# A change to a kernel

A Trainium2 kernel in raw Bass. Each change is traced through the code before it is run; then its result is given, and at the end why.

## The inputs

The reference program's inputs, by name, type and shape:

~~~text
x: float32 [8, 128, 256]
ctx_2048: float32 [8, 128, 256]
g_xattn: float32 [2]
g_ffn: float32 [2]
L0_xattn_ssm_kernel: float32 [16, 256]
L0_xattn_D: float32 [16]
L0_ffn_base_W: float32 [256, 256]
L0_ffn_router_W: float32 [32, 256]
L0_ffn_A: float32 [64, 256]
L0_ffn_B: float32 [256, 64]
L0_ffn_biases: float32 [64]
L1_xattn_wq: float32 [256, 256]
L1_xattn_bq: float32 [256]
L1_xattn_wkv: float32 [512, 256]
L1_xattn_bkv: float32 [512]
L1_xattn_wp: float32 [256, 256]
L1_xattn_bp: float32 [256]
L1_ffn_gate: float32 [8, 256]
L1_ffn_expert_bias: float32 [8]
L1_ffn_w1: float32 [8, 128, 256]
L1_ffn_w2: float32 [8, 256, 128]
L1_ffn_w3: float32 [8, 128, 256]
L1_ffn_shared_w1: float32 [128, 256]
L1_ffn_shared_w2: float32 [256, 128]
L1_ffn_shared_w3: float32 [128, 256]
~~~

## The kernel

This version passes the check below. Parts that the changes do not touch are left out, as marked.

~~~python
from contextlib import ExitStack
import concourse.bass as bass
from concourse import mybir
F32 = mybir.dt.float32
BF16 = mybir.dt.bfloat16
ALU = mybir.AluOpType
ACT = mybir.ActivationFunctionType
AX = mybir.AxisListType
P = 128
VW = 32
NB = 8
DM = 256
NH0, HD0 = 16, 8
NL = DM // P
NH1, HD1 = 16, 16
NR, RP, TOPK = 64, 2, 8
NE, HID = 8, 128
GT = 4
NG = NB // GT
EPS = 1e-5
QMAX = 127.0
SMIN = 1e-8
LORA = TOPK * 16.0 / TOPK
ROUND = 1.5 * 2.0 ** 23
GONE = -3.0e38
# ... lines 26 to 31 stand in the diff
EB_AT = BP_AT + DM
G_AT = EB_AT + NE
ROWS = G_AT + 4
class Steps:
    def __init__(self, eng, sem):
        self.eng, self.sem, self.n = eng, sem, 0
    def mark(self, ins):
        ins.then_inc(self.sem, 1)
        self.n += 1
    def wait(self):
        self.eng.wait_ge(self.sem, self.n)
def build(nc, x, ctxr, kern, consts, rows, cols, wff, bt, wkv, wqp, gate, w1, w3, w2, sw1, sw3, sw2, out):
    with ExitStack() as ctx:
        def sb(name, shape, dt=F32):
            return ctx.enter_context(nc.sbuf_tensor(name, shape, dt))
        def sem(name):
            return ctx.enter_context(nc.semaphore(name))
        PS = ctx.enter_context(nc.psum_tensor("PS", [P, 8, 512], F32))
        X = sb("X", [P, NB, DM])
        CT = sb("CT", [P, NL, NB, P])
        T_R = sb("T_R", [P, NH0 * 2 * P])
        R1 = sb("R1", [P, 12560])
        R2 = sb("R2", [P, 16384])
# ... lines 55 to 64 left out
        IDB = sb("IDB", [P, P], BF16)
# ... lines 66 to 71 left out
        RS = sb("RS", [P, NB])
# ... lines 73 to 80 left out
        I = CON[:, 0:P]
# ... lines 82 to 86 left out
        def carve(region, at=0):
            at = [at]
            def take(n, dt=F32):
                a = at[0]
                words = n if dt is F32 else n // 2
                at[0] += words
                v = region[:, a:a + words]
                return v if dt is F32 else v.bitcast(dt)
            return take
        t = carve(T_R)
# ... lines 97 to 109 left out
        t = carve(R1)
        KT = t(NB * 2 * P).rearrange("p (c b m) -> p c b m", b=NB, c=2)
        V = t(NB * NH1 * VW).rearrange("p (b h d) -> p b h d", b=NB, h=NH1)
        W1 = t(NL * NE * HID, BF16).rearrange("p (k e n) -> p k e n", k=NL, e=NE)
        W3 = t(NL * NE * HID, BF16).rearrange("p (k e n) -> p k e n", k=NL, e=NE)
        W2 = t(NE * DM, BF16).rearrange("p (e n) -> p e n", e=NE)
        SW1 = t(NL * HID).rearrange("p (k n) -> p k n", k=NL)
        SW3 = t(NL * HID).rearrange("p (k n) -> p k n", k=NL)
        SW2 = t(DM)
        GW = t(NL * NE).rearrange("p (k n) -> p k n", k=NL)
        HST = t(512)
        XPB = t(NB * DM).rearrange("p (b d) -> p b d", b=NB)
        Z0 = XPB
        t = carve(R3)
        WQI = t(4 * DM, BF16).rearrange("p (w k n) -> p w k n", w=2, k=NL)
        WQT = t(4 * DM).rearrange("p (a n) -> p a n", a=4)
        WQB = t(4 * DM, BF16).rearrange("p (a n) -> p a n", a=4)
        DG = t(2 * P).rearrange("p (a n) -> p a n", a=2)
        t = carve(R2)
        AZ = t(2 * DM).rearrange("p (a d) -> p a d", a=2)
        AT_ = t(2 * DM).rearrange("p (a d) -> p a d", a=2)
        AQ = t(2 * DM, BF16).rearrange("p (a d) -> p a d", a=2)
        AQT = t(2 * DM, BF16).rearrange("p (a k n) -> p a k n", a=2, k=NL)
        AQH = t(2 * DM).rearrange("p (a c n) -> p a c n", a=2, c=2)
        O = t(2 * DM).rearrange("p (a d) -> p a d", a=2)
        OT_ = t(2 * DM).rearrange("p (a d) -> p a d", a=2)
        OQ = t(2 * DM, BF16).rearrange("p (a d) -> p a d", a=2)
        OQT = t(2 * DM, BF16).rearrange("p (a k n) -> p a k n", a=2, k=NL)
        KBD = t(2 * 4 * P).rearrange("p (a c s m) -> p a c s m", a=2, c=2, s=2)
# ... lines 139 to 151 stand in the diff
        HT = t(2 * 512, BF16).rearrange("p (a n) -> p a n", a=2)
        AM, AS, AR = SM[:, 0:8], SM[:, 8:16], SM[:, 16:24]
        OM, OS, OR = SM[:, 24:32], SM[:, 32:40], SM[:, 40:48]
        MX1 = SM[:, 48:48 + 32].rearrange("p (a k) -> p a k", a=2)
        RO = SM[:, 80:80 + 32].rearrange("p (a k) -> p a k", a=2)
        take = carve(SM, 112)
        GE, GE1, GS, GM = (take(GT * NE).rearrange("p (b n) -> p b n", b=GT) for _ in range(4))
        GR, GL = (take(GT * NS).rearrange("p (b n) -> p b n", b=GT) for _ in range(2))
        GG = take(NB * NE).rearrange("p (b n) -> p b n", b=NB)
        L = {n: sem("ld_" + n) for n in ("x0", "x1", "kern", "lag", "g", "ctx", "k0", "k1", "k2", "k3", "con", "row", "col", "wff", "bt", "wkv",
                                         "wqp", "gate", "w1", "w3", "w2", "sw1", "sw3", "sw2")}
        ln0 = sem("ln0")
        gates = sem("gates")
        tanh = sem("tanh")
        rstd0 = sem("rstd0")
        z0 = sem("z0")
        nmr = sem("nmr")
        qtr = sem("qtr")
        qt = sem("qt")
        lag0 = sem("lag0")
        toep = sem("toep")
        wcast = sem("wcast")
# ... lines 174 to 220 left out
        a_s, a_mx, a_sub, a_et, a_ex, a_pv = (sem(n) for n in (
            "a_s",
            "a_mx",
            "a_sub",
            "a_et",
            "a_ex",
            "a_pv"))
        o_pe, o_nt = sem("o_pe"), sem("o_nt")
        o_n, o_q, o_tr, o_ev, o_mm, o_y, x3 = (sem(n) for n in (
            "o_n",
            "o_q",
            "o_tr",
            "o_ev",
            "o_mm",
            "o_y",
            "x3"))
        o_sc = sem("o_sc")
        y_d, x3_d = sem("y_d"), sem("x3_d")
        m_ln, m_rs, m_z, m_tr, m_zt, m_gl, m_ge, m_gt = (sem(n) for n in (
            "m_ln",
            "m_rs",
            "m_z",
            "m_tr",
            "m_zt",
            "m_gl",
            "m_ge",
            "m_gt"))
        e_xb, e_tr, e_td, e_h, e_si, e_ht, e_acc = (sem(n) for n in (
            "e_xb",
            "e_tr",
            "e_td",
            "e_h",
# ... lines 253 to 259 stand in the diff
        FOLD0 = 2
        FRT = 8
        AZT = 5
        ONT = 6
        LATE = 3
        MGT = 2 * GT + 4
        block = ctx.enter_context(nc.Block())
        AB = NL * NB
        CTH = CT[:, :, :, :].rearrange("p a b n -> p (a b) n")
        QTH = QT[:, :, :, :].rearrange("p a b n -> p (a b) n")
        def dve_has(h):
            return h % 4 == 0
        def upper(eng, h):
            k = CTH[:, :, HD0 * h:HD0 * h + HD0]
            return eng.tensor_tensor(KV[:, h % RING, :, 0:32].rearrange("p c (i j) -> p c i j", i=4),
                                     k[:, :, 0:4].unsqueeze(3).to_broadcast([P, AB, 4, 8]),
                                     k.unsqueeze(2).to_broadcast([P, AB, 4, 8]), ALU.mult)
        def lower(eng, h):
            k = CTH[:, :, HD0 * h + 4:HD0 * h + 8]
            return eng.tensor_tensor(KV[:, h % RING, :, 32:48].rearrange("p c (i j) -> p c i j", i=4),
                                     k.unsqueeze(3).to_broadcast([P, AB, 4, 4]),
                                     k.unsqueeze(2).to_broadcast([P, AB, 4, 4]), ALU.mult)
        def f_bank(b):
            return 5 if b == NB - 1 else 2 + b % 2
        def a_bank(b):
            return 4 if b < 2 else 6
        def o_bank(b):
            return 6 if b < NB - LATE else (b - NB + LATE) % 2
        def acc(g, j):
            return PS[:, ((0, 1), (6, 0))[g][j // 2], DM * (j % 2):DM * (j % 2) + DM]
        GE_AT = 3
        TC = [0, 2, 4, 10, NH0]
        PLAIN = 2
        UNITS = NG * (NE + 1)
        HALF = DM
        def gates_done(g):
# ... lines 296 to 301 stand in the diff
                lo, hi = TC[n], TC[n + 1]
                sp.dma_start(T[:, lo:hi, :], bass.AP(src.tensor, lo * 384, [[1, P], [384, hi - lo], [1, 2 * P]])
                             ).then_inc(L["k%d" % n], 16)
            def rows_in(n):
                sp.dma_start(X[:, GT * n:GT * n + GT, :], x[:, GT * n:GT * n + GT, :]).then_inc(L["x%d" % n], 16)
            rows_in(0)
            sp.dma_start(CT[:, :, :, :], ctxr).then_inc(L["ctx"], 16)
            rows_in(1)
            lags(0, kern)
            sp.dma_start(WKV[:, :, :], wkv).then_inc(L["wkv"], 16)
            sp.wait_ge(L["lag"], 16)
            lags(1, lagged)
            lags(2, lagged)
            lags(3, lagged)
            sp.dma_start(WFF[:, :, :], wff).then_inc(L["wff"], 16)
            sp.dma_start(BT[:, :], bt).then_inc(L["bt"], 16)
            sp.dma_start(WST[:, 0, :].rearrange("p (k e n) -> p k e n", k=NL, e=NE), w1).then_inc(L["w1"], 16)
            sp.dma_start(WST[:, 1, :].rearrange("p (k e n) -> p k e n", k=NL, e=NE), w3).then_inc(L["w3"], 16)
            sp.wait_ge(wcast, 1)
            sp.dma_start(WST[:, 0, :].rearrange("p (e n) -> p e n", e=NE), w2).then_inc(L["w2"], 16)
# ... lines 322 to 330 stand in the diff
            nc.gpsimd.memset(ONES[:, :], 1.0).then_inc(ones_s, 1)
            nc.gpsimd.memset(EPSC[:, :], EPS).then_inc(ones_s, 1)
            nc.gpsimd.memset(GL[:, :, :], FULL).then_inc(ones_s, 1)
            pool.wait_ge(L["kern"], 16)
            nc.gpsimd.tensor_tensor(KP[:, P - 1:P], KP[:, P - 1:P], KP[:, 383:384], ALU.add).then_inc(lag0, 1)
            pool.wait_ge(L["ctx"], 16)
            for h in range(NH0):
                if not dve_has(h):
                    if h >= RING:
                        pool.wait_ge(conv, h - RING + 1)
                    if h == 3:
                        pool.wait_ge(nmr, 2)
                    upper(nc.gpsimd, h).then_inc(kv_p, 1)
                    lower(nc.gpsimd, h).then_inc(kv_p, 1)
            pool.wait_ge(conv, NH0)
            nc.gpsimd.memset(V[:, :, :, 16:17], 1.0).then_inc(v_ones, 1)
            nc.gpsimd.memset(V[:, :, :, 17:VW], 0.0).then_inc(v_ones, 1)
            def bias_values(b):
                pool.wait_ge(vev, b + 1)
                v = V[:, b, :, 0:HD1]
                nc.gpsimd.tensor_tensor(v, v, ROW[:, BV_AT:BV_AT + DM].rearrange("p (h d) -> p h d", h=NH1), ALU.add
                                        ).then_inc(v_b, 1)
            def block_keys(b):
                if b == 0:
                    pool.wait_ge(kev, 2)
                if b == GT:
                    pool.wait_ge(kev, 2 * NG)
                if b == 2:
                    pool.wait_ge(a_s0, 2)
                elif b > 2:
                    pool.wait_ge(a_s, b - 2)
                for c in range(2):
                    nc.gpsimd.tensor_tensor(KBD[:, b % 2, c], KT[:, c, b, :].unsqueeze(1).to_broadcast([P, 2, P]),
                                            MASK.unsqueeze(2).to_broadcast([P, 2, P]), ALU.mult).then_inc(kbd, 1)
            def bias_rows(b):
                pool.wait_ge(x2, b + 1)
                nc.gpsimd.tensor_tensor(XPB[:, b, :], X[:, b, :], BPG[:, :], ALU.add).then_inc(xpb, 1)
            def finish(b):
                pool.wait_ge(o_y, b + 1)
                nc.gpsimd.tensor_tensor(Y[:, b % 2, :], Y[:, b % 2, :], SWPB[:, :], ALU.mult).then_inc(o_sc, 1)
                pool.wait_ge(o_sc, b + 1)
                nc.gpsimd.tensor_tensor(X[:, b, :], Y[:, b % 2, :], XPB[:, b, :], ALU.add).then_inc(x3, 1)
# ... lines 373 to 383 stand in the diff
                pair = PR[:, :, :, :, :].rearrange("p (a b) i h j -> p b a (i h j)", a=NL)[:, b]
                nc.gpsimd.tensor_tensor(pair[:, :, 0:512], pair[:, :, 0:512], pair[:, :, 512:1024], ALU.add
                                        ).then_inc(fold, 1)
            fold_sums(FOLD0)
            bias_values(0)
            fold_sums(FOLD0 + 1)
            for b in range(1, NB - 2):
                bias_values(b)
                if b + FOLD0 + 1 < NB:
                    fold_sums(b + FOLD0 + 1)
            pool.wait_ge(prep, PREP)
            pool.wait_ge(isum, NB)
            block_keys(0)
            bias_values(NB - 2)
            bias_values(NB - 1)
            block_keys(1)
            for b in range(NB - 2):
                bias_rows(b)
            pool.wait_ge(v_dg, 3)
            for b in range(2, NB):
                block_keys(b)
                if b < 4:
# ... lines 406 to 412 left out
            for u in range(2, NG * NE):
                expert_rows(u)
        @block.scalar
        def _(act):
# ... lines 417 to 423 left out
            def rstd(sem_in, count, lo, hi, done, base):
# ... lines 425 to 428 left out
                nc.scalar.activation(RS[:, lo:hi], LNV[:, lo:hi], ACT.Exp, scale=-0.5).then_inc(done, 1)
            for n in range(2):
                rstd(ln0, NB * (n + 1), GT * n, GT * n + GT, rstd0, 2 * n)
                if n == 1:
                    act.wait_ge(L["row"], 16)
                    nc.scalar.activation(TG[:, :], ROW[:, G_AT:G_AT + 4], ACT.Exp, scale=2.0).then_inc(gates, 1)
                act.wait_ge(nmr, n + 1)
                for b in range(GT * n, GT * n + GT):
                    nc.scalar.activation(Z0[:, b, :], X[:, b, :], ACT.Identity, bias=NMR[:, b:b + 1],
                                         scale=RS[:, b:b + 1]).then_inc(z0, 1)
# ... lines 439 to 445 left out
            for c in range(4):
                act.wait_ge(prep, 3 + 3 * (c + 1))
                nc.scalar.activation(WQB[:, c, :], WQT[:, c, :], ACT.Copy, bias=-ROUND).then_inc(wq_b, 1)
# ... lines 449 to 451 left out
            def keys_out(u):
                g, c = divmod(u, 2)
                act.wait_ge(ktr, u + 1)
                nc.scalar.activation(KT[:, c, GT * g:GT * g + GT, :],
                                     PS[:, 4, :].rearrange("p (b m) -> p b m", b=GT),
# ... lines 457 to 470 left out
            def f_exp(b):
                act.wait_ge(f_mm, b + 1)
                nc.scalar.activation(FE[:, b % 2, :], PS[:, 6 + b % 2, 0:32], ACT.Exp, scale=-1.0
                                     ).then_inc(f_ex, 1)
            def f_mev(b):
                act.wait_ge(f_mt, b + 1)
                nc.scalar.activation(FMT[0:NR, b % 2, :], PS[0:NR, f_bank(b), 0:P], ACT.Copy, scale=LORA
# ... lines 478 to 480 left out
            def a_zq_(b):
                act.wait_ge(a_z, AZT * (b + 1))
                nc.scalar.activation(AQ[:, b % 2, :], AT_[:, b % 2, :], ACT.Copy, bias=-ROUND).then_inc(a_zq, 1)
# ... lines 484 to 488 left out
            def a_q0_(b):
                act.wait_ge(a_mm, b + 1)
                nc.scalar.activation(Q0[:, b % 2, :], PS[:, a_bank(b), P:P + DM], ACT.Copy, scale=AS[:, b:b + 1]
                                     ).then_inc(a_q0, 1)
            def a_q_(b):
                act.wait_ge(a_qt, b + 1)
                for c in range(2):
                    nc.scalar.activation(AQH[:, b % 2, c, :], PS[:, a_bank(b), P * c:P * c + P], ACT.Identity,
                                         bias=COL[:, c:c + 1], scale=WS[:, c:c + 1]).then_inc(a_q, 1)
            def a_exp(b, k):
                act.wait_ge(a_et, 4 * b + k + 1)
# ... lines 500 to 505 left out
            def o_q_(b):
                act.wait_ge(o_n, ONT * (b + 1))
                nc.scalar.activation(OQ[:, b % 2, :], OT_[:, b % 2, :], ACT.Copy, bias=-ROUND).then_inc(o_q, 1)
            def o_y_(b):
# ... lines 510 to 514 left out
                nc.scalar.activation(Y[:, b % 2, :], PS[:, o_bank(b), P:P + DM], ACT.Copy, scale=OS[:, b:b + 1]
# ... lines 516 to 523 left out
            def m_zt_(b):
                act.wait_ge(m_tr, b + 1)
                nc.scalar.copy(MZT[:, b // GT, :, P * (b % GT):P * (b % GT) + P],
                               PS[:, 6, 0:DM].rearrange("p (k n) -> p k n", k=NL)).then_inc(m_zt, 1)
            def m_ge_(g):
                act.wait_ge(m_gl, g + 1)
                if g >= 1:
                    act.wait_ge(m_gt, gates_done(g - 1))
                logits = PS[:, 6, 0:GT * NE].rearrange("p (b n) -> p b n", b=GT)
                if g == 0:
                    nc.scalar.activation(GE[:, :, :], logits, ACT.Exp, scale=-1.0).then_inc(m_ge, 1)
                else:
                    nc.scalar.activation(GE[:, :, :], logits, ACT.Tanh, scale=0.5).then_inc(m_ge, 1)
# ... lines 537 to 571 left out
                if s + 2 < NB:
                    a_q0_(s + 2)
                if s >= 1:
                    a_exp(s - 1, 1)
                if s + 2 < NB:
                    a_q_(s + 2)
                if 1 <= s < NB - 3:
                    a_rstd(s + 3)
                if s >= 1:
                    a_exp(s - 1, 2)
                    a_exp(s - 1, 3)
                if s >= 3:
                    o_ev_(s - 3)
                if s + 3 < NB:
                    a_zq_(s + 3)
                if s >= 3:
                    o_y_(s - 3)
                if s >= 1:
                    o_pe_(s - 1)
                if s >= 5:
                    m_zt_(s - 5)
            def last_rows(u):
# ... lines 594 to 602 stand in the diff
                if v >= 2:
                    act.wait_ge(e_ht, v - 1)
                nc.scalar.activation(HS[:, v % 2, :], PS[:, 2 + 2 * (v % 2), :], ACT.Silu).then_inc(e_si, 1)
            a_exp(NB - 1, 0)
            o_q_(NB - 3)
            a_exp(NB - 1, 1)
            m_rstd(NB - 5)
            a_exp(NB - 1, 2)
            o_ev_(NB - 3)
            a_exp(NB - 1, 3)
            m_zt_(NB - 5)
            o_y_(NB - 3)
            o_pe_(NB - 1)
            o_q_(NB - 2)
            m_rstd(NB - 4)
            o_ev_(NB - 2)
            m_ge_(0)
            o_y_(NB - 2)
            m_zt_(NB - 4)
            o_q_(NB - 1)
            m_rstd(NB - 3)
# ... lines 624 to 642 stand in the diff
            for n in range(2):
                at = slice(HALF * n, HALF * n + HALF)
                nc.scalar.activation(HS[:, v % 2, at], PS[:, 2 + 2 * (v % 2), at], ACT.Silu).then_inc(last_si, 1)
        @block.vector
        def _(dve):
            V_ = nc.vector
            st = Steps(dve, ln0)
            def head_products(h):
                if h >= RING:
                    dve.wait_ge(conv, h - RING + 1)
                upper(V_, h).then_inc(kv_d, 1)
                lower(V_, h).then_inc(kv_d, 1)
            def toeplitz(h):
                if h in TC:
                    dve.wait_ge(L["k%d" % TC.index(h)], 16)
                V_.scalar_tensor_tensor(T[:, h, 0:P], J, ROW[:, D_AT + h:D_AT + h + 1], T[:, h, 0:P],
                                        ALU.mult, ALU.add).then_inc(toep, 1)
            def q_out(b):
                dve.wait_ge(qtr, b + 1)
                V_.tensor_scalar(QT[:, :, b, :], PS[:, 4 + b % 4, 0:DM].rearrange("p (a n) -> p a n", a=NL),
                                 TG[:, 0:1], None, ALU.mult).then_inc(qt, 1)
            def units_of(h):
# ... lines 665 to 667 left out
                at = 2 * (h % 3)
                C = PS[:, at:at + 2, :].rearrange("p a (b c) -> p (a b) c", b=NB)
# ... lines 670 to 672 left out
                V_.tensor_tensor(PR[:, :, 0:4, h, :], CU, q[:, :, 0:4].unsqueeze(3).to_broadcast([P, AB, 4, 8]),
                                 ALU.mult).then_inc(prod, 1)
                V_.tensor_tensor(PR[:, :, 4:8, h, 0:4], CU[:, :, :, 4:8].rearrange("p c j i -> p c i j"), q1, ALU.mult
                                 ).then_inc(prod, 1)
                V_.tensor_tensor(PR[:, :, 4:8, h, 4:8], C[:, :, 32:48].rearrange("p c (i j) -> p c i j", i=4), q1,
                                 ALU.mult).then_inc(prod, 1)
            def stats(n):
                dve.wait_ge(L["x%d" % n], 16)
                for b in range(GT * n, GT * n + GT):
                    st.mark(V_.bn_stats(ST6[:, b, :], X[:, b, :]))
                st.wait()
                for b in range(GT * n, GT * n + GT):
                    st.mark(V_.bn_aggr(MV[:, b, :], ST6[:, b, :]))
            def shifts(n):
                dve.wait_ge(rstd0, 2 * n + 2)
                half = slice(GT * n, GT * n + GT)
                V_.scalar_tensor_tensor(NMR[:, half], MV[:, half, 0:1].rearrange("p a b -> p (a b)"), -1.0,
                                        RS[:, half], ALU.mult, ALU.mult).then_inc(nmr, 1)
# ... lines 691 to 706 left out
            s_tg.mark(V_.tensor_scalar(TG[:, :], TG[:, :], -2.0, 1.0, ALU.mult, ALU.add))
# ... lines 708 to 713 left out
            def scales(c):
                pr.wait()
                pr.mark(V_.tensor_scalar(WS[:, c:c + 1], WR[:, c:c + 1], 1.0 / QMAX, SMIN, ALU.mult, ALU.max))
# ... lines 717 to 719 left out
                pr.mark(V_.tensor_scalar(WQT[:, c, :], WQP[:, c, :], WR[:, c:c + 1], ROUND, ALU.mult, ALU.add))
            for h in range(NH0):
# ... lines 722 to 724 left out
                if h == 5:
                    pr.mark(V_.tensor_copy(IDB[:, :], I))
                    pr.mark(V_.tensor_scalar(BPG[:, :], ROW[:, BP_AT:BP_AT + DM], TG[:, 1:2], None, ALU.mult))
# ... lines 728 to 732 left out
                if h == 12:
                    assert pr.n == PREP
                    for c in range(2):
                        st_dg.mark(V_.tensor_scalar(DG[:, c, :], I, WS[:, 2 + c:3 + c], None, ALU.mult))
            dve.wait_ge(swp, 1)
            st_dg.mark(V_.tensor_scalar(SWPB[:, :], PS[:, 7, 0:DM], TG[:, 1:2], None, ALU.mult))
# ... lines 739 to 749 left out
            def f_rows(b):
# ... lines 751 to 753 left out
                V_.tensor_scalar(FZ[:, b % 2, :], X[:, b, :], MV[:, b, 0:1], RS[:, b:b + 1], ALU.subtract, ALU.mult
                                 ).then_inc(f_z, 1)
            def f_route(b, k):
# ... lines 757 to 771 left out
                elif k == 5:
                    s.mark(V_.scalar_tensor_tensor(FSP[:, a, :], FR[:, a, :], GONE, FL[:, a, :], ALU.is_equal,
                                                   ALU.mult, accum_out=FSUM[:, a:a + 1]))
                elif k == 6:
                    s.mark(V_.reciprocal(FRS[:, a:a + 1], FSUM[:, a:a + 1]))
                else:
                    s.mark(V_.scalar_tensor_tensor(FMG[:, a, :], PS[:, 6 + a, 32:96], FRS[:, a:a + 1],
                                                   FSP[:, a, :], ALU.mult, ALU.mult))
            def f_out(b):
                dve.wait_ge(f_lo, b + 1)
                V_.scalar_tensor_tensor(X[:, b, :], PS[:, 6 + b % 2, 96:352], TG[:, 2:3], X[:, b, :], ALU.mult,
                                        ALU.add).then_inc(x2, 1)
            s_al, s_az, s_on = Steps(dve, a_ln), Steps(dve, a_z), Steps(dve, o_n)
# ... lines 785 to 791 left out
            def a_quant(b, k):
                a, s = b % 2, s_az
                s.wait()
                if k == 0:
                    dve.wait_ge(a_rs, 2 * (b + 1))
                    s.mark(V_.tensor_scalar(AZ[:, a, :], X[:, b, :], MV[:, b, 0:1], RS[:, b:b + 1],
                                            ALU.subtract, ALU.mult))
                elif k == 1:
                    s.mark(V_.tensor_reduce(AM[:, b:b + 1], AZ[:, a, :], AX.X, ALU.max, apply_absolute_value=True))
                elif k == 2:
                    s.mark(V_.tensor_scalar(AS[:, b:b + 1], AM[:, b:b + 1], 1.0 / QMAX, SMIN, ALU.mult, ALU.max))
                elif k == 3:
                    s.mark(V_.reciprocal(AR[:, b:b + 1], AS[:, b:b + 1]))
                else:
                    if b >= 2:
                        dve.wait_ge(a_zq, b - 1)
                    s.mark(V_.tensor_scalar(AT_[:, a, :], AZ[:, a, :], AR[:, b:b + 1], ROUND, ALU.mult, ALU.add))
# ... lines 809 to 816 left out
            def a_subtract(b, c):
                a, ks = b % 2, slice(8 * c, 8 * c + 8)
                dve.wait_ge(a_mx, 2 * b + c + 1)
                if b >= 2:
                    dve.wait_ge(a_et, 4 * (b - 2) + 2 * c + 2)
                V_.tensor_tensor(SS[:, a, ks, :], S4[:, ks, :], MX1[:, a, ks].unsqueeze(2).to_broadcast([P, 8, P]),
                                 ALU.subtract).then_inc(a_sub, 1)
            def o_norm(b, k):
# ... lines 825 to 830 left out
                elif k == 1:
                    s.mark(V_.tensor_tensor(O[:, a, :].rearrange("p (h d) -> p h d", h=NH1), o[:, :, 0:16],
                                            RO[:, a, :].unsqueeze(2).to_broadcast([P, NH1, HD1]), ALU.mult))
                elif k == 2:
                    s.mark(V_.tensor_reduce(OM[:, b:b + 1], O[:, a, :], AX.X, ALU.max, apply_absolute_value=True))
                elif k == 3:
                    s.mark(V_.tensor_scalar(OS[:, b:b + 1], OM[:, b:b + 1], 1.0 / QMAX, SMIN, ALU.mult, ALU.max))
                elif k == 4:
                    s.mark(V_.reciprocal(OR[:, b:b + 1], OS[:, b:b + 1]))
                else:
                    if b >= 2:
                        dve.wait_ge(o_q, b - 1)
                    s.mark(V_.tensor_scalar(OT_[:, a, :], O[:, a, :], OR[:, b:b + 1], ROUND, ALU.mult, ALU.add))
            s_ml, s_mg = Steps(dve, m_ln), Steps(dve, m_gt)
# ... lines 845 to 854 left out
            def m_rows(b):
                dve.wait_ge(m_rs, 2 * (b + 1))
                V_.tensor_scalar(MX[:, b, :], X[:, b, :], MV[:, b, 0:1], RS[:, b:b + 1], ALU.subtract, ALU.mult
                                 ).then_inc(m_z, 1)
            def m_gates(g, k):
                s = s_mg
                s.wait()
                if k == 0 and g == 1:
                    dve.wait_ge(m_ge, g + 1)
                    s.mark(V_.tensor_scalar(GS[:, :, :], GE[:, :, :], 0.5, 0.5, ALU.mult, ALU.add))
# ... lines 865 to 871 left out
                elif k == 2:
                    s.mark(V_.tensor_tensor(GL[:, :, 0:NE], GS[:, :, :],
                                            ROW[:, EB_AT:EB_AT + NE].unsqueeze(1).to_broadcast([P, GT, NE]), ALU.add))
                elif k == 3:
                    for j in range(GT):
                        s.mark(V_.max(GM[:, j, :], GL[:, j, :]))
                elif k == 4:
                    for j in range(GT):
                        s.mark(V_.match_replace(GR[:, j, :], GM[:, j, :], GL[:, j, :], GONE))
                else:
                    s.mark(V_.scalar_tensor_tensor(GG[:, GT * g:GT * g + GT, :], GR[:, :, 0:NE], GONE, GS[:, :, :],
                                                   ALU.is_equal, ALU.mult))
# ... lines 884 to 948 left out
                    o_norm(s - 2, 3)
                if new:
                    a_quant(s + 3, 0)
                if norm:
                    o_norm(s - 2, 4)
                if new:
                    a_quant(s + 3, 1)
                if norm:
                    o_norm(s - 2, 5)
                if new:
                    a_quant(s + 3, 2)
                if moe:
                    m_stats(s - 4, 0)
                if new:
                    a_quant(s + 3, 3)
                if moe:
                    m_stats(s - 4, 1)
                if new:
                    a_quant(s + 3, 4)
            def finish(b):
                dve.wait_ge(o_y, b + 1)
                V_.tensor_tensor(Y[:, b % 2, :], Y[:, b % 2, :], SWPB[:, :], ALU.mult).then_inc(y_d, 1)
# ... lines 971 to 980 stand in the diff
            o_norm(NB - 2, 1)
            m_stats(NB - 4, 0)
            o_norm(NB - 2, 2)
            m_stats(NB - 4, 1)
            for k in range(3, 6):
                o_norm(NB - 2, k)
            finish(NB - 3)
            o_norm(NB - 1, 0)
            m_rows(NB - 4)
            o_norm(NB - 1, 1)
            m_stats(NB - 3, 0)
            o_norm(NB - 1, 2)
            m_stats(NB - 3, 1)
            for k in range(3, 6):
                o_norm(NB - 1, k)
            finish(NB - 2)
            m_stats(NB - 2, 0)
            m_gates(0, 0)
            m_gates(0, 1)
            m_stats(NB - 2, 1)
            m_gates(0, 2)
            m_gates(0, 3)
# ... lines 1003 to 1018 stand in the diff
                    for n in range(2):
                        at = slice(HALF * n, HALF * n + HALF)
                        dve.wait_ge(last_si, n + 1)
                        V_.tensor_tensor(HT[:, v % 2, at], HS[:, v % 2, at], PS[:, 3 + 2 * (v % 2), at], ALU.mult
                                         ).then_inc(last_ht, 1)
                    for j in range(GT):
                        b = GT * g + j
                        dve.wait_ge(last_acc, j // 2 + 1)
                        V_.scalar_tensor_tensor(X[:, b, :], acc(g, j), TG[:, 3:4], X[:, b, :], ALU.mult, ALU.add
                                                ).then_inc(x4, 1)
                    break
                dve.wait_ge(e_si, v + 1)
                if v >= 2:
                    dve.wait_ge(e_acc, v - 1)
                dst = HT[:, v % 2, :] if e >= 1 else HST
                V_.tensor_tensor(dst, HS[:, v % 2, :], PS[:, 3 + 2 * (v % 2), :], ALU.mult).then_inc(e_ht, 1)
# ... lines 1035 to 1040 stand in the diff
                    for j in range(GT):
                        b = GT * g + j
                        V_.scalar_tensor_tensor(X[:, b, :], acc(g, j),
                                                TG[:, 3:4], X[:, b, :], ALU.mult, ALU.add).then_inc(x4, 1)
        @block.tensor
        def _(pe):
            M = nc.tensor.matmul
            TR = nc.tensor.transpose
            def q_transposes(bs):
                for b in bs:
                    pe.wait_ge(z0, b + 1)
                    if b >= 4:
                        pe.wait_ge(qt, b - 3)
                    for a in range(NL):
                        ins = TR(PS[:, 4 + b % 4, P * a:P * a + P], Z0[:, b, P * a:P * a + P], I)
                    ins.then_inc(qtr, 1)
            def convolve(h):
                if h < PLAIN:
                    pe.wait_ge(toep, h + 1)
                elif h in TC:
                    pe.wait_ge(L["k%d" % TC.index(h)], 16)
                if dve_has(h):
                    pe.wait_ge(kv_d, 2 * (h // 4 + 1))
# ... lines 1064 to 1070 left out
                at = 2 * (h % 3)
                one, two = (PS[:, k, :].rearrange("p (b c) -> p b c", b=NB)[:, :, 0:48] for k in (at, at + 1))
# ... lines 1073 to 1076 left out
            q_transposes(range(GT))
            convolve(0)
            q_transposes(range(GT, NB))
# ... lines 1080 to 1082 left out
            def keys(u, k):
                g, c = divmod(u, 2)
# ... lines 1085 to 1089 left out
                ins = M(PS[:, 4, :], WKV[:, k, P * c:P * c + P],
                        CT[:, k, GT * g:GT * g + GT, :], start=(k == 0), stop=(k == NL - 1))
# ... lines 1092 to 1102 left out
            for w in range(2):
                for k in range(NL):
                    for c in range(2):
                        at = ((w * NL + k) * 2 + c) * 64
                        ins = TR(PS[:, 6, at:at + 64].bitcast(BF16), WQB[:, 2 * w + c, P * k:P * k + P], IDB[:, :])
# ... lines 1108 to 1127 left out
            def f_transpose(b):
# ... lines 1129 to 1133 left out
                for k in range(NL):
                    ins = TR(PS[:, f_bank(b), P * k:P * k + P], FZ[:, b % 2, P * k:P * k + P], I)
# ... lines 1136 to 1148 left out
            def f_mid_t(b):
                pe.wait_ge(f_rt, FRT * (b + 1))
                TR(PS[0:NR, f_bank(b), 0:P], FMG[:, b % 2, :], I).then_inc(f_mt, 1)
# ... lines 1152 to 1157 left out
            def chain_free(s):
# ... lines 1159 to 1168 left out
                else:
                    pe.wait_ge(kev, 2 * NG)
            def a_transpose(b):
                pe.wait_ge(a_zq, b + 1)
                chain_free(b - 2)
                for k in range(NL):
                    at = 64 * k
                    ins = TR(PS[:, a_bank(b), at:at + 64].bitcast(BF16), AQ[:, b % 2, P * k:P * k + P], IDB[:, :])
# ... lines 1177 to 1183 left out
            def a_q_transpose(b):
                pe.wait_ge(a_q0, b + 1)
                for c in range(2):
                    ins = TR(PS[:, a_bank(b), P * c:P * c + P], Q0[:, b % 2, P * c:P * c + P], I)
# ... lines 1188 to 1210 left out
            def a_turn(b, k):
# ... lines 1212 to 1216 left out
                for h in range(4):
                    ins = TR(PS[:, 4 + k % 2, P * h:P * h + P], SS[:, b % 2, 4 * k + h, :], I)
                ins.then_inc(a_et, 1)
            def place(h):
                return 4 * (h % 8 // 2) + 2 * (h // 8) + h % 2
            def a_values(b, k):
                if b >= 1 and k == 0:
                    pe.wait_ge(o_n, ONT * (b - 1) + 2)
# ... lines 1225 to 1233 left out
            def o_rows(b):
                pe.wait_ge(o_pe, b + 1)
                for k in range(4):
                    ins = TR(PS[:, 7, P * k:P * k + P], OTS[:, b % 2, P * k:P * k + P], I)
                ins.then_inc(o_nt, 1)
            def o_transpose(b):
# ... lines 1240 to 1248 left out
                for k in range(NL):
                    at = 64 * k
                    ins = TR(PS[:, o_bank(b), at:at + 64].bitcast(BF16), OQ[:, b % 2, P * k:P * k + P], IDB[:, :])
# ... lines 1252 to 1290 left out
            def m_transpose(b):
# ... lines 1292 to 1294 left out
                elif b == GT:
# ... lines 1296 to 1298 left out
                for k in range(NL):
                    ins = TR(PS[:, 6, P * k:P * k + P], MX[:, b, P * k:P * k + P], I)
                ins.then_inc(m_tr, 1)
            def m_logits(g):
                if g == 0:
                    pe.wait_ge(L["gate"], 16)
                pe.wait_ge(m_zt, GT * (g + 1))
                for j in range(GT):
                    for k in range(NL):
                        ins = M(PS[:, 6, NE * j:NE * j + NE], MZT[:, g, k, P * j:P * j + P], GW[:, k, :],
                                start=(k == 0), stop=(k == NL - 1))
                ins.then_inc(m_gl, 1)
            for s in range(NB):
# ... lines 1312 to 1315 left out
                if s >= 2:
                    o_rows(s - 2)
                if s + 2 < NB:
                    a_project(s + 2)
                if s >= 1:
                    a_turn(s - 1, 1)
                if s + 2 < NB:
                    a_q_transpose(s + 2)
                if s >= 1:
                    a_turn(s - 1, 2)
                    a_turn(s - 1, 3)
                if s + 1 < NB:
                    a_scores(s + 1)
                if s >= 3:
                    o_transpose(s - 3)
                if s >= 1:
                    a_values(s - 1, 0)
                    a_values(s - 1, 2)
                if s >= 3:
                    o_project(s - 3)
                if s >= 1:
                    a_values(s - 1, 1)
# ... lines 1338 to 1359 stand in the diff
                    pe.wait_ge(a_sub, 2 * NB)
                elif n == 0:
                    pe.wait_ge(a_ex, 4 * NB)
# ... lines 1363 to 1369 stand in the diff
                g, e = divmod(v, NE + 1)
                if v < UNITS - 1:
                    pe.wait_ge(e_ht, v + 1)
                if v == 0:
                    pe.wait_ge(o_y, NB)
                elif e == 0:
                    pe.wait_ge(m_ge, NG)
                for j in range(GT):
                    if e == 0 and g == 1 and j == 2:
                        pe.wait_ge(x4, 2)
                    if v == UNITS - 1 and j % 2 == 0:
                        pe.wait_ge(last_ht, j // 2 + 1)
                    src = HT[:, v % 2, :] if e >= 1 else HST
                    ins = M(acc(g, j), src[:, P * j:P * j + P],
                            W2[:, e - 1, :] if e >= 1 else SW2, start=(e == 0 and j % 2 == 0),
                            stop=(e == NE), skip_group_check=True)
                    if v == UNITS - 1 and j % 2 == 1:
                        ins.then_inc(last_acc, 1)
                if v < UNITS - 1:
                    ins.then_inc(e_acc, 1)
            pe.wait_ge(wcast, 3)
            for name in ("sw1", "sw3", "sw2"):
                pe.wait_ge(L[name], 16)
            a_turn(NB - 1, 0)
            a_turn(NB - 1, 1)
            o_rows(NB - 2)
            o_transpose(NB - 3)
            a_turn(NB - 1, 2)
            m_transpose(NB - 5)
            a_turn(NB - 1, 3)
            o_project(NB - 3)
            for k in (0, 2, 1, 3):
                a_values(NB - 1, k)
            o_transpose(NB - 2)
            o_rows(NB - 1)
            m_logits(0)
            o_project(NB - 2)
            m_transpose(NB - 4)
            e_hidden(0, 0)
            o_transpose(NB - 1)
# ... lines 1410 to 1424 stand in the diff
                e_out(v - 1)
                if v == GE_AT - 1:
                    m_logits(1)
_OUT = ((8, 128, 256), "float32")
def kernel(**inputs):
    import numpy as np
    import concourse.bacc as bacc
    from concourse.bass_utils import run_bass_kernel_spmd
    def chunks(w):
        return np.ascontiguousarray(w.reshape(-1, P, w.shape[-1]).transpose(1, 0, 2))
    i = {k: np.asarray(v) for k, v in inputs.items()}
    kp = np.zeros((NH0, 384), np.float32)
    kp[:, P - 1:P - 1 + DM] = i["L0_xattn_ssm_kernel"]
    kp[:, 383] = i["L0_xattn_D"]
    eye = np.eye(P, dtype=np.float32)
    mask = np.where(np.arange(P)[:, None] // HD1 % 2 == np.arange(2)[None], HD1 ** -0.5, 0.0)
    consts = np.concatenate([eye, eye[::-1], mask], 1)
    row = np.concatenate([i["L0_xattn_D"], i["L0_ffn_biases"], i["L1_xattn_bkv"][DM:], i["L1_xattn_bp"],
                          i["L1_ffn_expert_bias"], i["g_xattn"], i["g_ffn"]])[None]
    col = np.concatenate([i["L1_xattn_bq"].reshape(2, P).T, i["L1_xattn_bkv"][:DM].reshape(2, P).T], 1)
    a = {
        "x": i["x"].transpose(1, 0, 2),
# ... lines 1447 to 1456 left out
        "w1": i["L1_ffn_w1"].transpose(2, 0, 1).reshape(NL, P, NE, HID).transpose(1, 0, 2, 3),
        "w3": i["L1_ffn_w3"].transpose(2, 0, 1).reshape(NL, P, NE, HID).transpose(1, 0, 2, 3),
# ... lines 1459 to 1470 left out
~~~

## The check

Each version is built for the chip and then run in the instruction-level simulator with its race detector on. The run must end, and the outputs must be finite and agree with the reference within bounds. A version can fail by a data race, a semaphore race, a deadlock, NaN or inf, wrong values, a read of memory that it has not written, or a refusal by the build. The simulator fills memory that was never written with NaN and refuses most reads of bytes that still belong to an earlier tile.

## Change 1, to the kernel above

~~~diff
--- before.py
+++ after.py
@@ -26,6 +26,7 @@
 FULL = 3.0e38
 NS = 14
 RING = 6
+XS = 4
 D_AT, BIAS_AT = 0, NH0
 BV_AT = BIAS_AT + NR
 BP_AT = BV_AT + DM
@@ -139,13 +140,15 @@
         SS = t(2 * 16 * P).rearrange("p (a k m) -> p a k m", a=2, k=16)
         ET = t(2 * 16 * P).rearrange("p (a k n) -> p a k n", a=2, k=16)
         t = carve(T_R)
-        XB = t(2 * GT * DM, BF16).rearrange("p (a b d) -> p a b d", a=2, b=GT)
-        XBT = t(2 * NL * 512, BF16).rearrange("p (a k n) -> p a k n", a=2, k=NL)
+        t(2048)
         Q0 = t(2 * DM).rearrange("p (a d) -> p a d", a=2)
         Y = t(2 * DM).rearrange("p (a d) -> p a d", a=2)
         OTS = t(2 * 512).rearrange("p (a n) -> p a n", a=2)
         t = carve(R2)
         MX = QT[:, :, :, :].rearrange("p a b n -> p (a b n)").rearrange("p (b d) -> p b d", b=NB)
+        s_at = carve(SS[:, :, :, :].rearrange("p a k m -> p (a k m)"))
+        XB = s_at(XS * GT * DM, BF16).rearrange("p (a b d) -> p a b d", a=XS, b=GT)
+        XBT = s_at(XS * NL * 512, BF16).rearrange("p (a j k n) -> p a j k n", a=XS, j=GT, k=NL)
         t2 = carve(CT[:, :, :, :].rearrange("p a b n -> p (a b n)"))
         MZT = t2(NG * NL * 512).rearrange("p (g k n) -> p g k n", g=NG, k=NL)
         HS = t(2 * 512).rearrange("p (a n) -> p a n", a=2)
@@ -253,7 +256,7 @@
             "e_si",
             "e_ht",
             "e_acc"))
-        e_xa = sem("e_xa")
+        e_xa, e_xd = sem("e_xa"), sem("e_xd")
         x4, stored = sem("x4"), sem("stored")
         last_si, last_ht, last_acc = sem("last_si"), sem("last_ht"), sem("last_acc")
         PREP = 15
@@ -296,6 +299,8 @@
             return MGT * (g + 1) - g
         def expert(v):
             return v - v // (NE + 1) - 1
+        def unit(u):
+            return u + 1 + u // NE
         @block.sync
         def _(sp):
             def lags(n, src):
@@ -322,9 +327,23 @@
             for name, dst, src in (("gate", GW, gate), ("sw1", SW1, sw1), ("sw3", SW3, sw3)):
                 sp.dma_start(dst, src).then_inc(L[name], 16)
             sp.dma_start(SW2, sw2).then_inc(L["sw2"], 16)
-            for b in range(NB):
+            def store(b):
                 sp.wait_ge(x4, b + 1)
                 sp.dma_start(out[b], X[:, b, :]).then_inc(stored, 16)
+            for u in range(NG * NE):
+                if u == 0:
+                    sp.wait_ge(a_et, 4 * NB)
+                sp.wait_ge(e_xb, 2 * (u + 1))
+                sp.wait_ge(e_xa, u + 1)
+                sp.wait_ge(e_xd, u + 1)
+                if u >= XS:
+                    sp.wait_ge(e_h, 2 * (unit(u - XS) + 1))
+                sp.dma_start(XBT[:, u % XS].rearrange("p j k n -> p (j k) n"),
+                             XB[:, u % XS].rearrange("p j d -> p (j d)"), transpose=True).then_inc(e_td, 16)
+                if u >= NG * NE - GT:
+                    store(u - (NG * NE - GT))
+            for b in range(GT, NB):
+                store(b)
             sp.wait_ge(stored, 16 * NB)
         @block.gpsimd
         def _(pool):
@@ -373,11 +392,13 @@
             def expert_rows(u):
                 g, e = divmod(u, NE)
                 pool.wait_ge(m_gt, gates_done(g))
-                if u >= 2:
-                    pool.wait_ge(e_tr, u - 1)
-                for j in range(GT - 1):
+                if u == 0:
+                    pool.wait_ge(a_et, 4 * NB)
+                if u >= XS:
+                    pool.wait_ge(e_td, 16 * (u - XS + 1))
+                for j in range(2):
                     b = GT * g + j
-                    nc.gpsimd.tensor_scalar(XB[:, u % 2, j, :], MX[:, b, :], GG[:, b, e:e + 1], 1.0,
+                    nc.gpsimd.tensor_scalar(XB[:, u % XS, j, :], MX[:, b, :], GG[:, b, e:e + 1], 1.0,
                                             ALU.mult, ALU.mult).then_inc(e_xb, 1)
             def fold_sums(b):
                 pool.wait_ge(prod, 3 * NH0)
@@ -594,9 +615,11 @@
                 g, e = divmod(u, NE)
                 b = GT * g + GT - 1
                 act.wait_ge(m_gt, gates_done(g))
-                if u >= 2:
-                    act.wait_ge(e_tr, u - 1)
-                nc.scalar.activation(XB[:, u % 2, GT - 1, :], MX[:, b, :], ACT.Copy, scale=GG[:, b, e:e + 1]
+                if u == 0:
+                    act.wait_ge(a_et, 4 * NB)
+                if u >= XS:
+                    act.wait_ge(e_td, 16 * (u - XS + 1))
+                nc.scalar.activation(XB[:, u % XS, GT - 1, :], MX[:, b, :], ACT.Copy, scale=GG[:, b, e:e + 1]
                                      ).then_inc(e_xa, 1)
             def silu(v):
                 act.wait_ge(e_h, 2 * v + 1)
@@ -624,19 +647,21 @@
             o_ev_(NB - 1)
             o_y_(NB - 1)
             last_rows(0)
+            last_rows(1)
             m_zt_(NB - 3)
             m_rstd(NB - 2)
             m_rstd(NB - 1)
             silu(0)
             m_zt_(NB - 2)
-            last_rows(1)
+            last_rows(2)
             m_zt_(NB - 1)
+            last_rows(3)
             for v in range(1, UNITS - 1):
-                if (v + 2) % (NE + 1) and v + 2 < UNITS:
-                    last_rows(expert(v + 2))
                 silu(v)
                 if v == GE_AT:
                     m_ge_(1)
+                if (v + XS) % (NE + 1) and v + XS < UNITS:
+                    last_rows(expert(v + XS))
             v = UNITS - 1
             act.wait_ge(e_h, 2 * v + 1)
             act.wait_ge(e_ht, v - 1)
@@ -971,10 +996,16 @@
                 dve.wait_ge(xpb, b + 1)
                 dve.wait_ge(y_d, b - (NB - LATE) + 1)
                 V_.tensor_tensor(X[:, b, :], Y[:, b % 2, :], XPB[:, b, :], ALU.add).then_inc(x3_d, 1)
-            def turned(u):
-                dve.wait_ge(e_tr, u + 1)
-                V_.tensor_copy(XBT[:, u % 2, :, :], PS[:, 7, :].bitcast(BF16).rearrange("p (k n) -> p k n", k=NL)
-                               ).then_inc(e_td, 1)
+            def third_rows(u):
+                g, e = divmod(u, NE)
+                b = GT * g + 2
+                dve.wait_ge(m_gt, gates_done(g))
+                if u == 0:
+                    dve.wait_ge(a_et, 4 * NB)
+                if u >= XS:
+                    dve.wait_ge(e_td, 16 * (u - XS + 1))
+                V_.tensor_scalar(XB[:, u % XS, 2, :], MX[:, b, :], GG[:, b, e:e + 1], 1.0, ALU.mult, ALU.mult
+                                 ).then_inc(e_xd, 1)
             dve.wait_ge(ones_s, 3)
             o_norm(NB - 2, 0)
             m_rows(NB - 5)
@@ -1003,16 +1034,17 @@
             m_rows(NB - 3)
             m_gates(0, 4)
             m_gates(0, 5)
+            third_rows(0)
+            third_rows(1)
             finish(NB - 1)
             m_stats(NB - 1, 0)
             m_stats(NB - 1, 1)
             m_rows(NB - 2)
-            turned(0)
+            third_rows(2)
             m_rows(NB - 1)
+            third_rows(3)
             for v in range(UNITS):
                 g, e = divmod(v, NE + 1)
-                if v >= 1 and (v + 1) % (NE + 1) and v + 1 < UNITS:
-                    turned(expert(v + 1))
                 dve.wait_ge(e_h, 2 * v + 2)
                 if v == UNITS - 1:
                     dve.wait_ge(e_acc, v - 1)
@@ -1035,6 +1067,8 @@
                 if GE_AT < v <= GE_AT + 3:
                     m_gates(1, 2 * (v - GE_AT - 1))
                     m_gates(1, 2 * (v - GE_AT - 1) + 1)
+                if v >= 1 and (v + XS) % (NE + 1) and v + XS < UNITS:
+                    third_rows(expert(v + XS))
                 if v == NE + 1:
                     g = 0
                     dve.wait_ge(e_acc, NE + 1)
@@ -1338,22 +1372,10 @@
                     a_values(s - 1, 3)
                 if s >= 5:
                     m_transpose(s - 5)
-            def e_turn(u):
-                pe.wait_ge(e_xb, (GT - 1) * (u + 1))
-                pe.wait_ge(e_xa, u + 1)
-                if u >= 1:
-                    pe.wait_ge(e_td, u)
-                else:
-                    pe.wait_ge(o_n, ONT * (NB - 1) + 2)
-                for k in range(NL):
-                    for j in range(GT):
-                        at = 256 * k + 64 * j
-                        ins = TR(PS[:, 7, at:at + 64].bitcast(BF16), XB[:, u % 2, j, P * k:P * k + P], IDB[:, :])
-                ins.then_inc(e_tr, 1)
             def e_hidden(v, n):
                 g, e = divmod(v, NE + 1)
                 if e >= 1 and n == 0:
-                    pe.wait_ge(e_td, expert(v) + 1)
+                    pe.wait_ge(e_td, 16 * (expert(v) + 1))
                 if v >= 2:
                     pe.wait_ge((e_si, e_ht)[n], v - 1)
                 elif n == 0 and v == 0:
@@ -1363,7 +1385,7 @@
                 w, sw = ((W1, SW1), (W3, SW3))[n]
                 for k in range(NL):
                     lhs = w[:, k, e - 1, :] if e >= 1 else sw[:, k, :]
-                    rhs = XBT[:, expert(v) % 2, k, :] if e >= 1 else MZT[:, g, k, :]
+                    rhs = XBT[:, expert(v) % XS, :, k, :] if e >= 1 else MZT[:, g, k, :]
                     ins = M(PS[:, 2 + 2 * (v % 2) + n, :], lhs, rhs, start=(k == 0), stop=(k == NL - 1))
                 ins.then_inc(e_h, 1)
             def e_out(v):
@@ -1410,15 +1432,12 @@
             o_project(NB - 1)
             e_hidden(0, 1)
             m_transpose(NB - 3)
-            e_turn(0)
             m_transpose(NB - 2)
             e_hidden(1, 0)
             m_transpose(NB - 1)
             e_hidden(1, 1)
             for v in range(1, UNITS + 1):
                 if v < UNITS:
-                    if (v + 1) % (NE + 1) and v + 1 < UNITS:
-                        e_turn(expert(v + 1))
                     if v >= 2:
                         e_hidden(v, 0)
                         e_hidden(v, 1)
~~~

### Trace

1. The hunks, in order.
- New constant `XS = 4`.
- `XB` and `XBT` leave T_R (a `t(2048)` hole stays) for `SS`, with four slots each.
- Semaphore `e_xd` is new.
- `unit(u)` is new.
- SP issues sixteen `transpose=True` DMAs from `XB` to `XBT`, each adding 16 to `e_td`; stores are interleaved.
- Pool writes rows j = 0, 1, ACT writes j = 3, DVE's `third_rows` writes j = 2; the reuse wait is now on `e_td`.
- `turned` and `e_turn` go, and with them the expert path's use of PSUM bank 7, the use of `e_tr` and a wait on `o_n`.
- `e_hidden` waits `e_td >= 16*(expert(v)+1)` and reads `XBT[:, slot, :, k, :]`.

2. Space. `SS` holds 2*16*128 = 4096 words. `XB` takes 4*4*256 bf16 = 2048 words; `XBT` takes 4*2*512 bf16 = 2048 words. That fills it exactly. The old T_R pair took 1024 + 1024 words, so `t(2048)` leaves `Q0`, `Y` and `OTS` where they were.

3. Can the new tiles overwrite live scores? The last reads of `SS` are `a_turn(NB-1, k)`, each ending in `ins.then_inc(a_et, 1)`. Four per block give 32 in all. Pool, ACT and DVE each wait `a_et >= 4 * NB` at u = 0 before writing `XB`, and SP waits likewise before writing `XBT`. Every `a_subtract` write precedes those reads. Closed.

4. Layout. The source is [128, 1024], with column index j*256 + 128*k + p; the destination is viewed `p (j k) n`, eight 128-wide blocks. Block j*2 + k holds row j, chunk k, transposed, and `XBT[:, s, :, k, :]` yields 4 by 128 = 512 columns, matching the PSUM output. Dtype is bf16, the partition count is 128, the destination is SBUF and the issuer is SP, which meets what the Trainium skill's DMA page requires for a plain DMA transpose. All transposes are on one stream, so the two-stream corruption does not apply.

5. Index runs. `unit(0)` = 1, `unit(7)` = 8, `unit(8)` = 10. DMA 4 waits `e_h >= 4`, which follows `e_hidden(1,1)`, the last reader of slot 0. DMA 12 waits `e_h >= 22`, after `e_hidden(10,1)`. On DVE and ACT, u = 0..3 are issued first; v = 1..4 give u = 4..7; v = 5 is skipped (9 % 9 = 0); v = 6..13 give u = 8..15. Each row is written once.

6. Does the order block? `third_rows(8)` at v = 6 needs `m_gt >= 23`; the last `m_gates(1, 5)` is issued at v = 6 just above it. ACT's `last_rows(8)` follows `silu(6)`, which DVE needs before those gates. `store(0)` follows DMA 12 on SP and waits `x4 >= 1`; DVE gives it at v = 9, where its own `third_rows(11)` needs only DMA 7. No cycle shows. Pool's first two `expert_rows` calls lie in omitted lines.

7. Producers of DVE's source. `third_rows(0)` reads `MX[:, 2, :]`. Its `m_rows(2)` is issued before the final `m_gates(0, ...)` marks, and the wait on `m_gt` = 12 comes after those. For g = 1, `m_rows(6)` precedes the loop, and the wait is 23. The `tensor_scalar` is SBUF to SBUF with one tensor input and a pointer scalar, legal on DVE.

8. Removed bank 7 waits. `e_turn(0)` waited for `o_n` so bank 7 could be reused. No printed expert code touches bank 7 now; accumulators are banks 0, 1, 6 and hidden banks are 2 to 5. Closed.

9. Is the count on `e_td` sound? SP's loop has no wait on `e_td`. For u = 0 to 3 its waits are `e_xb >= 2*(u+1)`, `e_xa >= u+1` and `e_xd >= u+1`; the producers of u = 1, 2, 3 have no `e_td` wait of their own, since their `e_td` wait starts at u >= XS. So DMA 1 may be issued while DMA 0 is still moving, and up to four are outstanding on one semaphore.

10. What can satisfy `pe.wait_ge(e_td, 16)` before `e_hidden(1, 0)`? The intended set is DMA 0's sixteen increments. The skill's DMA page says a DMA's increments come from engines that finish independently, and that with two DMAs in flight on one semaphore a wait for 16*(k+1) can pass before DMA k has landed, because the later DMA's early completions fill the count. Example: fifteen engines finish DMA 0 and one of them also finishes DMA 1; the value is 16 while one engine's share of slot 0 is missing. Being on the same SP queue does not help, as the page denies FIFO completion per issuing engine.

11. Does another wait rescue it? `e_hidden(1, 0)` otherwise waits only on hidden-bank and weight conditions, none tied to DMA 0's completion. The middle trip is the same: `third_rows(4)` waits `e_td >= 16` while DMAs 1 to 3 may run, and u = 9 waits 96 with DMAs 6 to 8 possibly out. The later guard on SP, `e_h` from `unit(u - XS)`, bounds outstanding transfers to about four, not one. The loads use a separate semaphore for each transfer (`k0`..`k3`, `x0`, `x1`), and `stored` is waited only at its full total of 128. `e_td` is the printed DMA semaphore with intermediate waits over overlapping transfers.

12. Weighing. Space, lifetimes, indices, operands and progress close. The remaining fault is the shared `e_td`, whose intermediate thresholds can be reached by increments of different DMAs. Stale `XBT` reads would be its consequence, but the ambiguous wait comes first. The forecast is a semaphore race; the doubt is whether the detector treats one queue's completions as ordered.

Verdict before the run: it fails with a semaphore race (chance of passing: 24 in 100).

### Result

The version failed with a semaphore race.

~~~text
SemaphoreRace: PE (I-2894) waits for semaphore $208 e_td >= 16, which can be met by SP (I-75) (incremented it to 16) and also by SP (I-79) (incremented it to 32): on hardware the wait may pass after either.
~~~

## Trying a fix

Steps 9 to 11 found it: PE's `e_td >= 16` before `e_hidden(1, 0)` can be fed by two SP transposes, whose reported running counts are 16 and 32. A repair can give each XB/XBT slot its own semaphore. The Pool, ACT and DVE reuse waits share the slip and need the same counts.

~~~diff
--- before.py
+++ after.py
@@ -258,4 +258,5 @@
             "e_acc"))
         e_xa, e_xd = sem("e_xa"), sem("e_xd")
+        e_td = [sem("e_td%d" % n) for n in range(XS)]
         x4, stored = sem("x4"), sem("stored")
         last_si, last_ht, last_acc = sem("last_si"), sem("last_ht"), sem("last_acc")
@@ -340,5 +341,5 @@
                     sp.wait_ge(e_h, 2 * (unit(u - XS) + 1))
                 sp.dma_start(XBT[:, u % XS].rearrange("p j k n -> p (j k) n"),
-                             XB[:, u % XS].rearrange("p j d -> p (j d)"), transpose=True).then_inc(e_td, 16)
+                             XB[:, u % XS].rearrange("p j d -> p (j d)"), transpose=True).then_inc(e_td[u % XS], 16)
                 if u >= NG * NE - GT:
                     store(u - (NG * NE - GT))
@@ -396,5 +397,5 @@
                     pool.wait_ge(a_et, 4 * NB)
                 if u >= XS:
-                    pool.wait_ge(e_td, 16 * (u - XS + 1))
+                    pool.wait_ge(e_td[u % XS], 16 * (u // XS))
                 for j in range(2):
                     b = GT * g + j
@@ -619,5 +620,5 @@
                     act.wait_ge(a_et, 4 * NB)
                 if u >= XS:
-                    act.wait_ge(e_td, 16 * (u - XS + 1))
+                    act.wait_ge(e_td[u % XS], 16 * (u // XS))
                 nc.scalar.activation(XB[:, u % XS, GT - 1, :], MX[:, b, :], ACT.Copy, scale=GG[:, b, e:e + 1]
                                      ).then_inc(e_xa, 1)
@@ -1004,5 +1005,5 @@
                     dve.wait_ge(a_et, 4 * NB)
                 if u >= XS:
-                    dve.wait_ge(e_td, 16 * (u - XS + 1))
+                    dve.wait_ge(e_td[u % XS], 16 * (u // XS))
                 V_.tensor_scalar(XB[:, u % XS, 2, :], MX[:, b, :], GG[:, b, e:e + 1], 1.0, ALU.mult, ALU.mult
                                  ).then_inc(e_xd, 1)
@@ -1376,5 +1377,5 @@
                 g, e = divmod(v, NE + 1)
                 if e >= 1 and n == 0:
-                    pe.wait_ge(e_td, 16 * (expert(v) + 1))
+                    pe.wait_ge(e_td[expert(v) % XS], 16 * (expert(v) // XS + 1))
                 if v >= 2:
                     pe.wait_ge((e_si, e_ht)[n], v - 1)
~~~

DMA u + XS is issued after `e_xb`, `e_xa` and `e_xd` from producers that waited for DMA u, and after `e_h` from its PE reader. So each slot's semaphore has one transfer outstanding, and counts 16 to 64 are unambiguous. Four semaphores are added; the numbering near 208 leaves room below 256. The remaining risk is a fault the first one hid: the transpose layout in the simulator, or Pool's left-out calls. Neither looks likely. Chance of passing: 79 in 100.

The patched version passed the check.

The pass confirms that one semaphore per slot removes the reported ambiguity; the patched version was not run on a chip. The patch cures the fault. The waits and the increment were changed together, so no run tests one hunk alone. Four slots and up to four transposes in flight remain, so no overlap is given up. The first `e_td` semaphore stays declared but unused, and the printed code shows no other wait on it to mend.

## Why change 1 failed

The deciding rule is in the message and on the Trainium skill's DMA page: a wait for one DMA's count is ambiguous when another DMA that it does not count can raise the same semaphore, ordered neither after the wait nor after the increments that the wait counts. Before the change DVE's `turned` raised `e_td` by 1 from its `tensor_copy`, one in-order engine, so each count named one copy.

A chip is exposed too: the page reports stale reads on trn2 from this pattern. PE could read an unfinished `XBT` slot, and the writers could overwrite `XB` rows still being read. This kernel on a chip: not run.

The trace in hindsight. The forecast before the run was right, and steps 9 to 11 decided it. The threshold of 96 at u = 9 and `stored` at 16 * 8 = 128 recount correctly.

The claim in step 7 that `m_rows(2)` is issued early rests on left-out lines, since the printed tail starts at `m_rows(NB-5)`. Step 6 says that Pool's first two `expert_rows` calls are left out.

The message settles step 12's doubt: two transposes on the SP queue were not taken as ordered. The patched version's pass, with the same layout and the `SS` reuse, agrees in the simulator with steps 2 to 8.

To carry over. When a change puts several DMAs on one semaphore, check for each wait whether a DMA that it does not count is ordered after that wait or after the increments that it counts. If it is ordered after neither, the count is ambiguous; issue from one queue does not order their completions.
